# A change to a kernel

A Trainium2 kernel in raw Bass. Each change is traced through the code before it is run; then its result is given, and at the end why.

## The inputs

From the reference program:

~~~python
kernel_name = 'mk_seq_postln_d2_jaxref_r8_6c1e16'
~~~

The reference program's inputs, by name, type and shape:

~~~text
L0_attn_x: float32 [4, 512, 512]
L0_attn_A_log: float32 [512, 16]
L0_attn_D: float32 [512]
L0_attn_x_proj_w: float32 [48, 512]
L0_attn_dt_proj_w: float32 [512, 16]
L0_attn_dt_proj_b: float32 [512]
L0_ffn_router_w: float32 [512, 16]
L0_ffn_router_b: float32 [16]
L0_ffn_router_bias: float32 [16]
L0_ffn_ew1: float32 [16, 512, 128]
L0_ffn_eb1: float32 [16, 128]
L0_ffn_ew2: float32 [16, 512, 128]
L0_ffn_eb2: float32 [16, 128]
L0_ffn_ew3: float32 [16, 128, 512]
L0_ffn_eb3: float32 [16, 512]
L0_ffn_sw1: float32 [512, 256]
L0_ffn_sb1: float32 [256]
L0_ffn_sw2: float32 [512, 256]
L0_ffn_sb2: float32 [256]
L0_ffn_sw3: float32 [256, 512]
L0_ffn_sb3: float32 [512]
L1_attn_w_q: float32 [512, 512]
L1_attn_w_k: float32 [512, 512]
L1_attn_w_v: float32 [512, 512]
L1_attn_w_o: float32 [512, 512]
L1_ffn_w1: float32 [1792, 512]
L1_ffn_w1_scale: float32 [14, 4]
L1_ffn_w3: float32 [1792, 512]
L1_ffn_w3_scale: float32 [14, 4]
L1_ffn_w2: float32 [512, 1792]
L1_ffn_w2_scale: float32 [4, 14]
~~~

## The kernel

This version passes the check below. Parts that the changes do not touch are left out, as marked.

~~~python
from contextlib import ExitStack
import numpy as np
import concourse.bass as bass
from concourse import mybir
F32 = mybir.dt.float32
F32R = mybir.dt.float32r
ALU = mybir.AluOpType
ACT = mybir.ActivationFunctionType
AX = mybir.AxisListType
P = 128
BATCH, SEQ, DIM = 4, 512, 512
TOK = BATCH * SEQ
KC = DIM // P
TILES = TOK // P
NB = 512
BLOCKS = TOK // NB
PER_BLOCK = NB // P
STATE, RANK = 16, 16
EXPERTS, GROUPS, INTER = 16, 4, 128
MLPS = EXPERTS + 2
TOP = 2
TURN = 4
SORTED = -(-(TOP * TILES + EXPERTS - 1) // TURN) * TURN
WUP = 2 * KC * INTER
WN = WUP + DIM
HEADS, DK = 32, 16
GHEADS = P // DK
UNITS = BATCH * KC
# ... lines 29 to 35 left out
class Chain:
    def __init__(self, eng, sem):
        self.eng, self.sem, self.base, self.n = eng, sem, 0, 0
# ... lines 39 to 41 left out
    def settle(self):
        self.eng.wait_ge(self.sem, self.base + self.n)
    def enter(self, i, per):
        self.start, self.per = self.base + self.n, per
        self.base, self.n = self.start + i * per, 0
    def leave(self, times):
        assert self.n == self.per, (self.n, self.per)
        self.base, self.n = self.start + times * self.per, 0
# ... lines 50 to 63 left out
    def sb(name, shape, dt=F32):
        return ctx.enter_context(nc.sbuf_tensor(f"{tag}_{name}", shape, dt))
    def ps(name, shape):
        return ctx.enter_context(nc.psum_tensor(f"{tag}_{name}", shape, F32))
    def sem(name):
        sems.append(ctx.enter_context(nc.semaphore(f"{tag}_{name}")))
        return sems[-1]
# ... lines 71 to 74 left out
class Ahead:
    def __init__(self, nc, ctx, tag):
        sb, _, sem = scoped(nc, ctx, tag)
        self.raw = sb("raw", [P, KC * DIM])
        self.hi, self.lo = sb("hi", [P, KC * DIM], F32R), sb("lo", [P, KC * DIM], F32R)
        self.landed, self.hi_ready, self.lo_ready = sem("landed"), sem("hi_ready"), sem("lo_ready")
    def load(self, sp, src):
        sp.dma_start(self.raw[:].rearrange("p (c e) -> p c e", c=KC),
                     src.rearrange("(c p) e -> p c e", p=P)).then_inc(self.landed, 16)
    def split(self, pool):
        pool.wait_ge(self.landed, 16)
        pool.tensor_scalar(self.hi[:], self.raw[:], 1.0, 0.0, ALU.mult, ALU.add).then_inc(self.hi_ready, 1)
        pool.wait_ge(self.hi_ready, 1)
        pool.tensor_tensor(self.lo[:], self.raw[:], self.hi[:].bitcast(F32), ALU.subtract).then_inc(self.lo_ready, 1)
def three(pe, out, lh, ll, rh, rl, first, last):
    pe.matmul(out, lh, rh, start=first, stop=False)
    pe.matmul(out, lh, rl, start=False, stop=False)
    return pe.matmul(out, ll, rh, start=False, stop=last)
def ssm(nc, a, g):
    with ExitStack() as ctx:
        sb, ps, sem = scoped(nc, ctx, "ssm", reused=True)
# ... lines 96 to 105 stand in the diff
        alog = sb("alog", [P, KC, STATE])
        minus_a = sb("minus_a", [P, KC, STATE])
# ... lines 108 to 124 stand in the diff
        y = ps("y", [P, KC, NB])
        gaps, consts, zeroed, loaded, x_in = sem("gaps"), sem("consts"), sem("zeroed"), sem("loaded"), [sem(f"x_in{b}") for b in range(BATCH)]
        rows_ready, rows_copied, c_hi_ready, c_lo_ready = sem("rows_ready"), sem("rows_copied"), sem("c_hi_ready"), sem("c_lo_ready")
        stored, cleared, a_ready, d1_ready = [sem("stored0"), sem("stored1")], sem("cleared"), sem("a_ready"), sem("d1_ready")
# ... lines 129 to 145 stand in the diff
            sp.dma_start(wdt[:], a["dtprojT"]).then_inc(loaded, 16)
            sp.dma_start(dtb[:], a["dtb"]).then_inc(loaded, 16)
            sp.wait_ge(gaps, 1)
            for k in range(3):
                sp.dma_start(wx[:, :, k * GAP:k * GAP + STATE],
                             a["xprojT"].rearrange("(c p) r -> p c r", p=P)[:, :, k * STATE:(k + 1) * STATE]).then_inc(loaded, 16)
            sp.dma_start(alog[:], a["alog"].rearrange("(c p) n -> p c n", p=P)).then_inc(loaded, 16)
            sp.dma_start(d1[:], a["dcoef"]).then_inc(loaded, 16)
# ... lines 154 to 168 stand in the diff
                    sp.wait_ge(stored[b % 2], 32 * (b // 2 + 1))
                if n >= RING:
                    sp.wait_ge(dbx_ready, n - RING + 1)
                sp.dma_start(bbc[:, n % RING, :], g.brow_dram[m, b].partition_broadcast(P)).then_inc(b_in[n % RING], 16)
                if pooled(n):
                    if by_pool(n) >= RING:
# ... lines 175 to 214 stand in the diff
                                        bbc[:, n % RING, :].unsqueeze(1).to_broadcast([P, KC, NB]),
                                        ALU.mult).then_inc(dbx_ready, 1)
            def weigh_last(n):
                k = by_pool(n)
                pool.wait_ge(c_in[k % RING], 16 * (k // RING + 1))
                pool.wait_ge(h_ready, KC * (n + 1))
                if k >= 2:
# ... lines 222 to 244 stand in the diff
        def _(act):
            act.wait_ge(loaded, 112)
            nc.scalar.activation(minus_a[:], alog[:], ACT.Exp).then_inc(a_ready, 1)
            def copy_rows(b):
                act.wait_ge(rows_ready, b + 1)
                if b >= 2:
# ... lines 251 to 332 stand in the diff
            nc.vector.tensor_scalar(d1[:], d1[:], 1.0, None, ALU.add).then_inc(d1_ready, 1)
# ... lines 334 to 345 stand in the diff
                dve.wait_ge(c_ready, n + 1)
                if k >= 2:
                    dve.wait_ge(y_own, k - 1)
                nc.vector.tensor_tensor(hc[:, k % 2, :], cbc[:], h[:, n % 2, c, :], ALU.mult).then_inc(hc_ready, 1)
            def sums(b, c):
                if c < LAST:
                    dve.wait_ge(y_own, by_dve(STATE * (b + 1) - 1) + c + 1)
# ... lines 353 to 368 stand in the diff
                        else:
                            dve.wait_ge(hp_ready, by_pool(n - 1))
                    nc.vector.tensor_tensor_scan(h[:, n % 2, c, :], da[:, i % 2, :], dbx[:, n % 2, c, :], 0.0,
                                                 ALU.mult, ALU.add).then_inc(h_ready, 1)
                    if c:
# ... lines 374 to 385 stand in the diff
        def _(pe):
            def project_rows(b, c):
# ... lines 388 to 413 stand in the diff
                if n % STATE == 0:
# ... lines 415 to 429 stand in the diff
                    pe.matmul(y[:, c, :], g.ident[:], hp[:, k % 2, :], start=(m == 0),
                              stop=(m == STATE - 1)).then_inc(y_pool, 1)
                else:
                    k = by_dve(n) + c
                    pe.wait_ge(hc_ready, k + 1)
# ... lines 435 to 471 stand in the diff
    with ExitStack() as ctx:
        sb, ps, sem = scoped(nc, ctx, tag, reused=by_feature)
        stats = sb("stats", [P, TILES, 6])
        mv = sb("mv", [P, TILES, 2])
        std = sb("std", [P, TILES])
        rstd = sb("rstd", [P, TILES])
        eps = sb("eps", [P, 1])
        if quantise:
            amax, scale, inv = (sb(n, [P, TILES, KC]) for n in ("amax", "scale", "inv"))
            xq = sb("xq", [P, 2, DIM])
        RING = 4
        pr = [ps(f"pr{k}", [P, DIM]) for k in range(RING)] if by_feature else None
        pt = [ps(f"pt{k}", [P, KC, P]) for k in range(2)] if out is None else None
        x_ready = sem("x_ready")
        if by_feature:
            turned = sem("turned")
        if gather:
            GRING = 4
            rows = sb("rows", [P, GRING, TOP, DIM])
# ... lines 491 to 504 left out
        if gather:
            @block.gpsimd
            def _(pool):
                for t in range(TILES):
                    if t >= GRING:
                        pool.wait_ge(added, TOP * (t - GRING + 1))
                    for k in range(TOP):
                        nc.gpsimd.indirect_dma_start(rows[:, t % GRING, k, :], None, g.sorted_y,
                                                     bass.IndirectOffsetOnAxis(g.at[:, k, t:t + 1], 0)
                                                     ).then_inc(gathered[t % GRING], 16)
                ahead[1](pool)
        elif ahead:
            @block.gpsimd
            def _(pool):
                ahead[1](pool)
        @block.tensor
        def _(pe):
            def turn_in(t):
                if t >= RING:
                    pe.wait_ge(x_ready, t - RING + 1)
                for c in range(KC):
                    mm = pe.transpose(pr[t % RING][:, c * P:(c + 1) * P], g.XT[:, c, t * P:(t + 1) * P], g.ident[:])
# ... lines 527 to 530 left out
            for t in range(TILES + 1):
                if by_feature and 0 < t <= TILES - RING + 1:
                    turn_in(t + RING - 2)
                if t and out is None:
# ... lines 535 to 538 left out
                    for c in range(KC):
                        cols = slice(c * P, (c + 1) * P)
                        mm = pe.transpose(pt[m % 2][:, c, :], xq[:, m % 2, cols] if quantise else g.X[:, m, cols],
                                          g.ident[:])
                    mm.then_inc(x_turned, 1)
        @block.vector
        def _(dve):
# ... lines 546 to 548 left out
            def low_part(m):
                dve.wait_ge(hi_ready, m + 1)
                cols = slice(m * P, (m + 1) * P)
                nc.vector.tensor_tensor(g.XL[:, :, cols], pt[m % 2][:], g.XH[:, :, cols].bitcast(F32),
                                        ALU.subtract).then_inc(lo_ready, 1)
            def largest(m):
                dve.wait_ge(x_ready, m + 1)
                nc.vector.tensor_reduce(amax[:, m, :], g.X[:, m, :].rearrange("p (c k) -> p c k", k=P), AX.X,
                                        ALU.max, apply_absolute_value=True).then_inc(amax_ready, 1)
            def block_scale(m):
                dve.wait_ge(amax_ready, m + 1)
                nc.vector.tensor_scalar(scale[:, m, :], amax[:, m, :], 1.0 / FP8_MAX, 1e-12, ALU.mult,
                                        ALU.add).then_inc(scale_ready, 1)
            def inverse(m):
                dve.wait_ge(scale_ready, m + 1)
                nc.vector.reciprocal(inv[:, m, :], scale[:, m, :]).then_inc(inv_ready, 1)
            def quantised(m):
# ... lines 566 to 568 left out
                for c in range(KC):
                    cols = slice(c * P, (c + 1) * P)
                    nc.vector.tensor_scalar(xq[:, m % 2, cols], g.X[:, m, cols], inv[:, m, c:c + 1],
                                            scale[:, m, c:c + 1], ALU.mult, ALU.mult).then_inc(xq_ready, 1)
            def add_row(t, k):
# ... lines 574 to 577 left out
                nc.vector.scalar_tensor_tensor(out=g.Y[:, t, :], in0=rows[:, t % GRING, k, :],
                                               scalar=g.weight[:, k, t:t + 1], in1=g.Y[:, t, :],
                                               op0=ALU.mult, op1=ALU.add).then_inc(added, 1)
# ... lines 581 to 592 left out
            def centre(m):
                dve.wait_ge(rstd_ready, m + 1)
                nc.vector.tensor_scalar(g.X[:, m, :], source(m), mv[:, m, 0:1], rstd[:, m:m + 1], ALU.subtract,
# ... lines 596 to 600 left out
            elif quantise:
                stages = [(0, stats_of), (2, block_scale), (1, inverse_std), (0, variance), (2, inverse), (1, centre),
                          (2, quantised), (1, largest), (LAG, low_part)]
            elif out is None:
# ... lines 605 to 610 left out
        def _(act):
            act.wait_ge(eps_ready, 1)
            for t in range(TILES + LAG):
                if t >= LAG and out is None:
                    m = t - LAG
                    act.wait_ge(x_turned, m + 1)
                    nc.scalar.activation(g.XH[:, :, m * P:(m + 1) * P], pt[m % 2][:], ACT.Copy).then_inc(hi_ready, 1)
                if t < TILES:
                    act.wait_ge(var_ready, t + 1)
                    nc.scalar.activation(std[:, t:t + 1], mv[:, t, 1:2], ACT.Sqrt, bias=eps[:, 0:1]).then_inc(std_ready, 1)
                if quantise and 1 <= t <= TILES:
                    act.wait_ge(x_ready, t)
                    nc.scalar.activation(g.Y[:, t - 1, :], g.X[:, t - 1, :], ACT.Copy).then_inc(y_copied, 1)
        @block.sync
        def _(sp):
            if ahead:
                ahead[0](sp)
            if out is not None:
                rows = out.rearrange("(t p) d -> p t d", p=P)
                for t in range(0, TILES, 2):
                    sp.wait_ge(x_ready, t + 2)
                    sp.dma_start(rows[:, t:t + 2, :], g.X[:, t:t + 2, :]).then_inc(stored, 16)
# ... lines 633 to 640 left out
def shared_split(pool, g):
    pool.memset(g.router[:], 0.0).then_inc(g.router_pads, 1)
    for s in range(2):
        pool.wait_ge(g.shared_in[s], 16)
        pool.tensor_scalar(g.wh[s][:], g.raw[s][:, 0:WN], 1.0, 0.0, ALU.mult, ALU.add).then_inc(g.shared_hi, 1)
        pool.wait_ge(g.shared_hi, s + 1)
        pool.tensor_tensor(g.wl[s][:], g.raw[s][:, 0:WN], g.wh[s][:].bitcast(F32), ALU.subtract).then_inc(g.shared_lo, 1)
def route_and_share(nc, a, g):
    with ExitStack() as ctx:
        sb, ps, sem = scoped(nc, ctx, "route", reused=True)
# ... lines 651 to 654 left out
        b3 = sb("b3", [P, DIM])
        taken = 0
        def spare(shape):
            nonlocal taken
            n = int(np.prod(shape[1:]))
            flat = g.sums[0:shape[0], taken:taken + n]
# ... lines 661 to 669 left out
        one, two, three_ = (sb(n, [P, TILES]) for n in ("one", "two", "three"))
        gT = sb("gT", [P, TOK])
        upper, ones = sb("upper", [P, P]), sb("ones", [P, P])
        steps, before, tile_no = spare([P, TILES]), spare([P, EXPERTS, EXPERTS]), spare([P, SORTED])
# ... lines 674 to 679 left out
        at = spare([P, TOP, TILES])
# ... lines 681 to 686 left out
        py = [ps(f"py{k}", [P, DIM]) for k in range(PER_BLOCK)]
# ... lines 688 to 690 left out
        loaded, consts, pads = sem("loaded"), sem("consts"), sem("pads")
# ... lines 692 to 694 left out
        g_ready, u_ready, s_ready, hh_ready = sem("g_ready"), sem("u_ready"), sem("s_ready"), sem("hh_ready")
        h_ready, hl_ready, y_ready, y_added = sem("h_ready"), sem("hl_ready"), sem("y_ready"), sem("y_added")
        STEPS = 2 * BLOCKS
# ... lines 698 to 709 left out
        def _(pool):
            nc.gpsimd.memset(b3[:], 0.0).then_inc(pads, 1)
            nc.gpsimd.memset(ones[:], 1.0).then_inc(consts, 1)
            pool.wait_ge(consts, 1)
            nc.gpsimd.affine_select(out=upper[:], in_=ones[:], compare_op=ALU.is_gt, fill=0.0, base=0,
                                    pattern=[[1, P]], channel_multiplier=-1).then_inc(consts, 1)
# ... lines 716 to 781 left out
        def _(act):
# ... lines 783 to 790 left out
            for q in range(STEPS):
# ... lines 792 to 794 left out
                nc.scalar.activation(silu[:, q % 2, :], pg[q % 2][:], ACT.Silu,
                                     bias=g.raw[q // BLOCKS][:, WN:WN + 1]).then_inc(s_ready, 1)
# ... lines 797 to 801 left out
        def _(dve):
# ... lines 803 to 888 left out
            def add(q):
                for j in range(PER_BLOCK):
# ... lines 891 to 894 left out
                    base = g.X if q < BLOCKS else g.Y
# ... lines 896 to 901 left out
def sorted_experts(nc, a, g):
    with ExitStack() as ctx:
        sb, ps, sem = scoped(nc, ctx, "exp", reused=True)
# ... lines 905 to 913 left out
        py = [ps(f"py{k}", [P, DIM]) for k in range(2)]
        x_in, w_in = [sem(f"x_in{k}") for k in range(TURN)], [sem(f"w_in{k}") for k in range(TURN)]
# ... lines 916 to 918 left out
        x_turned, xl_ready, u_ready, h_ready = sem("x_turned"), sem("xl_ready"), sem("u_ready"), sem("h_ready")
# ... lines 920 to 1003 left out
        def _(act):
# ... lines 1005 to 1017 left out
            def gate(j, s):
                act.wait_ge(g_ready, j + 1)
                act.wait_ge(h_ready, j - 1 + AHEAD)
                nc.scalar.activation(silu[s % 2][:], pgu[s % 2][0][:, 0:P], ACT.Silu,
                                     bias=raw[s][:, WN:WN + 1]).then_inc(s_ready, 1)
# ... lines 1023 to 1052 left out
        sb, ps, sem = scoped(nc, ctx, "proj")
# ... lines 1054 to 1139 left out
def attend(nc, a, g):
    with ExitStack() as ctx:
        sb, ps, sem = scoped(nc, ctx, "att")
        SET = 4
        PAIRS = SET // 2
        ROWS = P // 2
        SETS = BATCH * HEADS // SET
        RING = 5
        STEPS = 4
        LEAD = 8
        TOTAL = SETS * STEPS
        TERMS = 3 * DK
        USED = TERMS + 2 * SET
# ... lines 1153 to 1170 left out
        minus_hi, minus_lo, max_turned, rows_ready, divided = (sem("minus_hi"), sem("minus_lo"), sem("max_turned"),
                                                               sem("rows_ready"), sem("divided"))
# ... lines 1173 to 1192 left out
        def load(sp, w):
# ... lines 1194 to 1197 left out
            for dst, which, parts in ((qs, 0, (0, 0, 1)), (ks, 1, (0, 1, 0))):
                for r, part in enumerate(parts):
                    src = g.qk_dram[which, part, unit, half * SET * DK:(half + 1) * SET * DK, :]
                    for k in range(2):
                        at = k * ROWS + r * DK
# ... lines 1203 to 1207 left out
        def load_max(sp, w):
            sp.wait_ge(rows_ready, w + 1)
            for k in range(2):
                at = k * ROWS + TERMS
# ... lines 1212 to 1215 left out
        def _(sp):
# ... lines 1217 to 1219 left out
            for slot in range(RING):
                for k in range(2):
                    at = k * ROWS + TERMS
# ... lines 1223 to 1232 left out
        def _(pool):
            nc.gpsimd.memset(select[:].bitcast(F32), 0.0).then_inc(selects, 1)
            for part in range(2):
                pool.wait_ge(selects, part + 1)
                nc.gpsimd.affine_select(out=select[:], in_=select[:].bitcast(F32), compare_op=ALU.not_equal, fill=1.0,
                                        base=-part * SET, pattern=[[-1, 2], [-2, PAIRS], [0, NB]],
                                        channel_multiplier=1).then_inc(selects, 1)
            g.wo.split(pool)
        @block.tensor
        def _(pe):
# ... lines 1243 to 1252 left out
            def first(step, pair):
# ... lines 1254 to 1259 left out
                for k in range(2):
                    m = 4 * step + 2 * pair + k
                    at = slice(k * ROWS, k * ROWS + TERMS)
# ... lines 1263 to 1271 left out
            def second(step, pair):
# ... lines 1273 to 1278 left out
                for k in range(2):
                    at = slice(k * ROWS, k * ROWS + USED)
# ... lines 1281 to 1327 left out
        def _(act):
            def exps(step, pair):
# ... lines 1330 to 1333 left out
                nc.scalar.activation(prob[step % 2][:, js, :], p_second[second_place(step, pair) % 2][:], ACT.Exp,
                                     scale=DK ** -0.5).then_inc(exp_done, 1)
            def copy_rows(w):
                act.wait_ge(max_turned, w + 1)
                if w >= 2:
                    act.wait_ge(m_in[(w - 2) % RING], 32 * ((w - 2) // RING + 1))
                nc.scalar.activation(rows[w % 2][:], p_second[maxima_place(w) % 2][0:2 * SET, 0, :],
                                     ACT.Copy).then_inc(rows_ready, 1)
# ... lines 1342 to 1357 left out
        def _(dve):
# ... lines 1359 to 1376 left out
            def divide(s):
# ... lines 1378 to 1384 left out
                tile, at = s // per * PER_BLOCK, s % per * SET * DK
# ... lines 1386 to 1409 left out
        sb, ps, sem = scoped(nc, ctx, "wo")
# ... lines 1411 to 1455 left out
class PairWeights:
    PAIR = 2 * P
    W13 = KC * 2 * PAIR
    WN = W13 + 2 * DIM
    PIECE = 512
    PIECES = WN // PIECE
    def __init__(self, nc, ctx, a):
        sb, _, sem = scoped(nc, ctx, "pairs")
# ... lines 1464 to 1479 left out
    def scale(self, pool, p):
# ... lines 1481 to 1486 left out
    def split(self, pool, p):
        s = p % 2
        for k in range(self.PIECES):
            at = slice(k * self.PIECE, (k + 1) * self.PIECE)
# ... lines 1491 to 1497 left out
def quantised_mlp(nc, a, g, out):
    with ExitStack() as ctx:
        sb, ps, sem = scoped(nc, ctx, "ffn")
        f = g.pair_weights
        PAIR, W13, wh, wl = f.PAIR, f.W13, f.wh, f.wl
        STEPS = FPAIRS * TILES
        LAST = STEPS - TILES
        EARLY = 8
# ... lines 1506 to 1509 left out
        scale = sb("scale", [P, 2])
# ... lines 1511 to 1520 left out
        py = [ps(f"py{k}", [P, DIM]) for k in range(2)]
        g_ready, s_ready, h_ready = sem("g_ready"), sem("s_ready"), sem("h_ready")
# ... lines 1523 to 1683 left out
    g.sorted_x = nc.dram_tensor("sorted_x", [SORTED * P, DIM], F32, kind="Internal").ap()
    g.sorted_y = nc.dram_tensor("sorted_y", [SORTED * P, DIM], F32, kind="Internal").ap()
    with ExitStack() as ctx:
        sb, _, sem = scoped(nc, ctx, "all")
        g.ident = sb("ident", [P, P])
        g.gate = sb("gate", [P, MLPS, TILES])
        g.weight, g.at = sb("weight", [P, TOP, TILES]), sb("at", [P, TOP, TILES], mybir.dt.int32)
        g.owner = sb("owner", [1, SORTED], mybir.dt.int32)
        sums = sb("sums", [P, KC * TOK])
        g.sums = sums
        g.XT = sums[:].rearrange("p (c t) -> p c t", c=KC)
        g.Y = sums[:].rearrange("p (t d) -> p t d", t=TILES)
        g.X = sb("X", [P, TILES, DIM])
# ... lines 1697 to 1787 left out
~~~

## The check

Each version is built for the chip and then run in the instruction-level simulator with its race detector on. The run must end, and the outputs must be finite and agree with the reference within bounds. A version can fail by a data race, a semaphore race, a deadlock, NaN or inf, wrong values, a read of memory that it has not written, or a refusal by the build. The simulator fills memory that was never written with NaN and refuses most reads of bytes that still belong to an earlier tile. The race detector takes semaphore waits and drains, with what follows from them, as order. Queue order serves between TensorE's matmuls and transposes, except in the row-tile case below; on another engine it does not order a compute instruction's write after an earlier compute instruction's read, whatever the distance. It also counts as data races, when nothing orders them, two engines on one PSUM bank and 32-partition quadrant, reads included; two matmuls from different row tiles of one tiling mode into one bank and quadrant; and two Pool instructions in which different Q7 cores both read or both write the same 16 partitions, the cores being counted from each operand's start partition. A wait on an engine's compute instruction covers its earlier compute instructions. Most reads of SBUF or PSUM bytes last written under another tensor's name are refused, padding included.

## Change 1, to the kernel above

~~~diff
--- before.py
+++ after.py
@@ -96,10 +96,10 @@
         GAP = 32
         ROWS = 2 * GAP + STATE
         AT_B, AT_C = slice(GAP, GAP + STATE), slice(2 * GAP, 2 * GAP + STATE)
+        AT_LO, BOTH = slice(3 * GAP, 3 * GAP + STATE), slice(2 * GAP, 4 * GAP)
         RING = 4
         STEPS = BATCH * STATE
         LAST = KC - 1
-        CLEARS = SORTED // BATCH
         wx = sb("wx", [P, KC, ROWS])
         wdt = sb("wdt", [RANK, DIM])
         dtb = sb("dtb", [P, KC])
@@ -108,17 +108,18 @@
         d1 = sb("d1", [P, KC])
         zero = sb("zero", [P, DIM])
         rows = sb("rows", [ROWS, 2, NB])
-        c_hi, c_lo = (sb(n, [ROWS, 2, NB], F32R) for n in ("c_hi", "c_lo"))
-        sel = sb("sel", [ROWS, STATE, P], F32R)
+        c_parts = sb("c_parts", [P, BATCH, NB], F32R)
+        sel = sb("sel", [P, STATE, P], F32R)
         dt, u = (sb(n, [P, 2, KC, NB]) for n in ("dt", "u"))
-        mag, pos, nrest, ln = (g.X[:, k * KC:(k + 1) * KC, :] for k in range(4))
+        ln = sb("ln", [P, KC, NB])
+        mag = g.X[:, 0:2 * KC, :].rearrange("p (s c) t -> p s c t", s=2)
+        pos = g.X[:, 2 * KC:4 * KC, :].rearrange("p (s c) t -> p s c t", s=2)
         bbc = sb("bbc", [P, RING, NB])
         cbs = sb("cbs", [P, RING, NB])
         dbx = sb("dbx", [P, 2, KC, NB])
         h = sb("h", [P, 2, KC, NB])
         hc = sb("hc", [P, 2, NB])
         hp = sb("hp", [P, 2, NB])
-        mask_of = sb("mask", [P, 2, NB])
         da = ps("da", [P, 2, NB])
         cbc = ps("cbc", [P, NB])
         aux = ps("aux", [P, NB])
@@ -129,17 +130,21 @@
         z_ready, mag_ready, pos_ready, e_ready = sem("z_ready"), sem("mag_ready"), sem("pos_ready"), sem("e_ready")
         one_ready, nrest_ready, ln_ready = sem("one_ready"), sem("nrest_ready"), sem("ln_ready")
         mask_ready, masked, dt_summed, dt_ready, u_ready = sem("mask_ready"), sem("masked"), sem("dt_summed"), sem("dt_ready"), sem("u_ready")
+        pos0_ready, rest0_ready, low0_ready, part0_ready = sem("pos0_ready"), sem("rest0_ready"), sem("low0_ready"), sem("part0_ready")
+        masked0, dt0_ready, u0_ready = sem("masked0"), sem("dt0_ready"), sem("u0_ready")
         b_in, c_in = [sem(f"b_in{k}") for k in range(RING)], [sem(f"c_in{k}") for k in range(RING)]
-        dbx_ready, h_ready, hc_ready, hp_ready = sem("dbx_ready"), sem("h_ready"), sem("hc_ready"), sem("hp_ready")
+        dbx0_ready, dbx_ready, h_ready, hc_ready, hp_ready = sem("dbx0_ready"), sem("dbx_ready"), sem("h_ready"), sem("hc_ready"), sem("hp_ready")
         y_own, y_pool, y_read = sem("y_own"), sem("y_pool"), sem("y_read")
         da_ready, c_ready = sem("da_ready"), sem("c_ready")
         block = ctx.enter_context(nc.Block())
         def pooled(n):
-            return n % STATE not in (9, 10, 11, 13)
+            return n // STATE == BATCH - 1 or n % STATE not in (5, 6)
         def by_pool(n):
             return sum(pooled(k) for k in range(n))
         def by_dve(n):
             return KC * n - by_pool(n)
+        def made(b, c):
+            return KC * (b - 1) + c + 1
         @block.sync
         def _(sp):
             sp.dma_start(g.XT[:, :, 0:NB], a["xT"].rearrange("(c p) t -> p c t", p=P)[:, :, 0:NB]).then_inc(x_in[0], 16)
@@ -154,15 +159,11 @@
             for b in range(1, BATCH):
                 sp.dma_start(g.XT[:, :, b * NB:(b + 1) * NB],
                              a["xT"].rearrange("(c p) t -> p c t", p=P)[:, :, b * NB:(b + 1) * NB]).then_inc(x_in[b], 16)
-            sp.wait_ge(zeroed, 1)
             def store_rows(b):
                 sp.wait_ge(rows_copied, b + 1)
                 sp.dma_start(g.brow_dram[:, b, :], rows[AT_B, b % 2, :]).then_inc(stored[b % 2], 16)
                 sp.dma_start(g.crow_dram[:, b, :], rows[AT_C, b % 2, :]).then_inc(stored[b % 2], 16)
             store_rows(0)
-            for b in range(BATCH):
-                at = g.sorted_x.rearrange("(t p) d -> p t d", p=P)[:, b * CLEARS:(b + 1) * CLEARS, :]
-                sp.dma_start(at, zero[:].unsqueeze(1).to_broadcast([P, CLEARS, DIM])).then_inc(cleared, 16)
             for n in range(STEPS):
                 b, m = n // STATE, n % STATE
                 if m == 0:
@@ -175,40 +176,51 @@
                         sp.wait_ge(hp_ready, by_pool(n) - RING + 1)
                     sp.dma_start(cbs[:, by_pool(n) % RING, :], g.crow_dram[m, b].partition_broadcast(P)
                                  ).then_inc(c_in[by_pool(n) % RING], 16)
-                if m == 5 and b + 1 < BATCH:
-                    store_rows(b + 1)
-            sp.wait_ge(cleared, 16 * BATCH)
+                if n == 1:
+                    store_rows(1)
+                if m == 9 and b + 2 < BATCH:
+                    store_rows(b + 2)
+                if n == RING:
+                    sp.wait_ge(zeroed, 1)
+                if RING <= n < RING + SORTED:
+                    sp.dma_start(g.sorted_x.rearrange("(t p) d -> p t d", p=P)[:, n - RING, :], zero[:]).then_inc(cleared, 16)
+            sp.wait_ge(cleared, 16 * SORTED)
         @block.gpsimd
         def _(pool):
             nc.gpsimd.memset(wx[:], 0.0).then_inc(gaps, 1)
-            nc.gpsimd.memset(zero[:], 0.0).then_inc(zeroed, 1)
             nc.gpsimd.memset(sel[:].bitcast(F32), 0.0).then_inc(consts, 1)
+            nc.gpsimd.memset(c_parts[:].bitcast(F32), 0.0).then_inc(consts, 1)
             nc.gpsimd.memset(g.ident[:], 0.0).then_inc(consts, 1)
-            pool.wait_ge(consts, 2)
-            nc.gpsimd.affine_select(out=sel[AT_C], in_=sel[AT_C].bitcast(F32), compare_op=ALU.not_equal, fill=1.0, base=0,
-                                    pattern=[[-1, STATE], [0, P]], channel_multiplier=1).then_inc(consts, 1)
             pool.wait_ge(consts, 3)
             nc.gpsimd.affine_select(out=g.ident[:], in_=g.ident[:], compare_op=ALU.not_equal, fill=1.0, base=0,
                                     pattern=[[-1, P]], channel_multiplier=1).then_inc(consts, 1)
-            def mask(b, c):
-                pool.wait_ge(nrest_ready, KC * b + c + 1)
+            pool.wait_ge(consts, 4)
+            nc.gpsimd.affine_select(out=sel[AT_C], in_=sel[AT_C].bitcast(F32), compare_op=ALU.not_equal, fill=1.0, base=0,
+                                    pattern=[[-1, STATE], [0, P]], channel_multiplier=1).then_inc(consts, 1)
+            pool.wait_ge(consts, 5)
+            nc.gpsimd.affine_select(out=sel[AT_LO], in_=sel[AT_LO].bitcast(F32), compare_op=ALU.not_equal, fill=1.0, base=0,
+                                    pattern=[[-1, STATE], [0, P]], channel_multiplier=1).then_inc(consts, 1)
+            pool.wait_ge(consts, 6)
+            nc.gpsimd.memset(zero[:], 0.0).then_inc(zeroed, 1)
+            def masked_ln(b, c):
+                pool.wait_ge(mask_ready, made(b, c))
                 pool.wait_ge(ln_ready, b + 1)
-                nc.gpsimd.tensor_scalar(mask_of[:, c % 2, :], nrest[:, c, :], -float(2 ** 23), 1.0, ALU.mult,
-                                        ALU.min).then_inc(mask_ready, 1)
-            def masked_ln(b, c):
-                pool.wait_ge(mask_ready, KC * b + c + 1)
-                nc.gpsimd.tensor_tensor(ln[:, c, :], ln[:, c, :], mask_of[:, c % 2, :], ALU.mult).then_inc(masked, 1)
+                nc.gpsimd.tensor_tensor(ln[:, c, :], ln[:, c, :], dt[:, b % 2, c, :], ALU.mult).then_inc(masked, 1)
             def scaled_x(b, c):
-                pool.wait_ge(dt_ready, KC * b + c + 1)
+                pool.wait_ge(dt_ready, made(b, c))
                 pool.wait_ge(x_in[b], 16)
-                if b >= 2:
-                    pool.wait_ge(dbx_ready, STATE * (b - 1))
                 nc.gpsimd.tensor_tensor(u[:, b % 2, c, :], dt[:, b % 2, c, :], g.XT[:, c, b * NB:(b + 1) * NB],
                                         ALU.mult).then_inc(u_ready, 1)
+            def first_inputs():
+                pool.wait_ge(b_in[0], 16)
+                for c in range(KC):
+                    pool.wait_ge(u0_ready, c + 1)
+                    mul = nc.gpsimd.tensor_tensor(dbx[:, 0, c, :], u[:, 0, c, :], bbc[:, 0, :], ALU.mult)
+                    mul.then_inc(dbx0_ready if c < LAST else dbx_ready, 1)
             def inputs(n):
                 pool.wait_ge(b_in[n % RING], 16 * (n // RING + 1))
                 if n % STATE == 0:
-                    pool.wait_ge(u_ready, KC * (n // STATE + 1))
+                    pool.wait_ge(u_ready, made(n // STATE, LAST))
                 if n >= 2:
                     pool.wait_ge(h_ready, KC * (n - 1))
                 nc.gpsimd.tensor_tensor(dbx[:, n % 2], u[:, n // STATE % 2],
@@ -222,23 +234,20 @@
                     pool.wait_ge(y_pool, k - 1)
                 nc.gpsimd.tensor_tensor(hp[:, k % 2, :], cbs[:, k % RING, :], h[:, n % 2, LAST, :],
                                         ALU.mult).then_inc(hp_ready, 1)
-            for c in range(KC):
-                mask(0, c)
-                masked_ln(0, c)
-            for c in range(KC):
-                scaled_x(0, c)
             for n in range(STEPS):
                 b, m = n // STATE, n % STATE
-                inputs(n)
+                if n == 0:
+                    first_inputs()
+                else:
+                    inputs(n)
                 if n >= 2 and pooled(n - 2):
                     weigh_last(n - 2)
                 if b + 1 < BATCH:
-                    if m in (10, 11):
-                        for c in range(2 * (m - 10), 2 * (m - 10) + 2):
-                            mask(b + 1, c)
-                            masked_ln(b + 1, c)
-                    if m >= 12:
-                        scaled_x(b + 1, m - 12)
+                    if m in (7, 8):
+                        masked_ln(b + 1, 2 * (m - 7))
+                        masked_ln(b + 1, 2 * (m - 7) + 1)
+                    if m in (11, 12, 13, 15):
+                        scaled_x(b + 1, (11, 12, 13, 15).index(m))
             weigh_last(STEPS - 2)
             weigh_last(STEPS - 1)
         @block.scalar
@@ -251,82 +260,97 @@
                     act.wait_ge(stored[b % 2], 32 * (b // 2))
                     act.wait_ge(z_ready, KC * (b - 1))
                 nc.scalar.activation(rows[:, b % 2, :], aux[0:ROWS, :], ACT.Copy).then_inc(rows_copied, 1)
-            def copy_c(b):
-                if b >= 2:
-                    act.wait_ge(c_ready, STATE * (b - 1))
-                nc.scalar.activation(c_hi[AT_C, b % 2, :], aux[AT_C, :], ACT.Copy).then_inc(c_hi_ready, 1)
             def z_of(b, c):
-                return y[:, c, :] if b == 0 else aux[:]
+                return y[:, c, :] if b < 2 else aux[:]
             def magnitude(b, c):
                 act.wait_ge(z_ready, KC * b + c + 1)
-                if b:
-                    act.wait_ge(dt_summed, KC * b)
-                nc.scalar.activation(mag[:, c, :], z_of(b, c), ACT.Abs, bias=dtb[:, c:c + 1]).then_inc(mag_ready, 1)
+                if b == 2:
+                    act.wait_ge(low0_ready, c + 1)
+                    act.wait_ge(ln_ready, 1)
+                if b > 2:
+                    act.wait_ge(dt_summed, made(b - 2, c))
+                nc.scalar.activation(mag[:, b % 2, c, :], z_of(b, c), ACT.Abs, bias=dtb[:, c:c + 1]).then_inc(mag_ready, 1)
             def positive(b, c):
-                nc.scalar.activation(pos[:, c, :], z_of(b, c), ACT.Relu, bias=dtb[:, c:c + 1]).then_inc(pos_ready, 1)
+                act.wait_ge(z_ready, KC * b + c + 1)
+                if b == 2:
+                    act.wait_ge(part0_ready, c + 1)
+                if b > 2:
+                    act.wait_ge(dt_summed, made(b - 2, c))
+                nc.scalar.activation(pos[:, b % 2, c, :], z_of(b, c), ACT.Relu, bias=dtb[:, c:c + 1]).then_inc(pos_ready, 1)
             def exponential(b, c):
                 act.wait_ge(mag_ready, KC * b + c + 1)
-                nc.scalar.activation(mag[:, c, :], mag[:, c, :], ACT.Exp, scale=-1.0).then_inc(e_ready, 1)
+                nc.scalar.activation(mag[:, b % 2, c, :], mag[:, b % 2, c, :], ACT.Exp, scale=-1.0).then_inc(e_ready, 1)
             def one(b, c):
                 act.wait_ge(e_ready, KC * b + c + 1)
-                nc.scalar.activation(ln[:, c, :], mag[:, c, :], ACT.Identity, bias=1.0).then_inc(one_ready, 1)
+                if b == 1:
+                    act.wait_ge(dt0_ready, c + 1)
+                else:
+                    act.wait_ge(dt_summed, made(b - 1, c))
+                nc.scalar.activation(ln[:, c, :], mag[:, b % 2, c, :], ACT.Identity, bias=1.0).then_inc(one_ready, 1)
             def negative_rest(b, c):
-                act.wait_ge(one_ready, KC * b + c + 1)
-                nc.scalar.activation(nrest[:, c, :], ln[:, c, :], ACT.Identity, bias=1.0, scale=-1.0).then_inc(nrest_ready, 1)
+                act.wait_ge(one_ready, made(b, c))
+                if b >= 2:
+                    act.wait_ge(dbx_ready, STATE * (b - 1))
+                nc.scalar.activation(u[:, b % 2, c, :], ln[:, c, :], ACT.Identity, bias=1.0, scale=-1.0).then_inc(nrest_ready, 1)
+            def mask(b, c):
+                act.wait_ge(nrest_ready, made(b, c))
+                if b == 2:
+                    act.wait_ge(da_ready, KC * STATE)
+                    act.wait_ge(u0_ready, c + 1)
+                if b > 2:
+                    act.wait_ge(da_ready, KC * STATE * (b - 1))
+                    act.wait_ge(u_ready, made(b - 2, c))
+                nc.scalar.activation(dt[:, b % 2, c, :], u[:, b % 2, c, :], ACT.Sign, scale=-1.0).then_inc(mask_ready, 1)
             def logarithm(b):
-                act.wait_ge(nrest_ready, KC * (b + 1))
-                nc.scalar.activation(ln[:], mag[:], ACT.Ln, bias=1.0).then_inc(ln_ready, 1)
+                act.wait_ge(e_ready, KC * (b + 1))
+                if b:
+                    act.wait_ge(nrest_ready, made(b, LAST))
+                nc.scalar.activation(ln[:], mag[:, b % 2], ACT.Ln, bias=1.0).then_inc(ln_ready, 1)
             def copy_dt(b, c):
-                act.wait_ge(dt_summed, KC * b + c + 1)
-                if b >= 2:
-                    act.wait_ge(da_ready, KC * STATE * (b - 1))
-                    act.wait_ge(u_ready, KC * (b - 1))
-                nc.scalar.activation(dt[:, b % 2, c, :], dt_sum(b, c), ACT.Copy).then_inc(dt_ready, 1)
-            def dt_sum(b, c):
-                return y[:, c, :] if b == 0 else aux[:]
+                act.wait_ge(dt_summed, made(b, c))
+                nc.scalar.activation(dt[:, b % 2, c, :], aux[:], ACT.Copy).then_inc(dt_ready, 1)
             copy_rows(0)
-            copy_c(0)
             for c in range(KC):
                 magnitude(0, c)
-                positive(0, c)
+                exponential(0, c)
+            logarithm(0)
+            copy_rows(1)
             for c in range(KC):
-                exponential(0, c)
-            for c in range(KC):
-                one(0, c)
-                negative_rest(0, c)
-            logarithm(0)
-            for c in range(KC):
-                copy_dt(0, c)
+                magnitude(1, c)
+                positive(1, c)
             for i in range(STEPS * KC):
                 n, c = i // KC, i % KC
-                b, m = n // STATE, n % STATE
+                b, j = n // STATE, i % (STATE * KC)
                 if i >= 2:
                     act.wait_ge(h_ready, i - 1)
                 if i == 0:
                     act.wait_ge(a_ready, 2)
-                if m == 0:
-                    act.wait_ge(dt_ready, KC * b + c + 1)
+                if n == 0:
+                    act.wait_ge(dt0_ready, c + 1)
+                elif n % STATE == 0:
+                    act.wait_ge(dt_ready, made(b, c))
                 nc.scalar.activation(da[:, i % 2, :], dt[:, b % 2, c, :], ACT.Exp,
-                                     scale=minus_a[:, c, m:m + 1]).then_inc(da_ready, 1)
+                                     scale=minus_a[:, c, n % STATE:n % STATE + 1]).then_inc(da_ready, 1)
+                if b + 2 < BATCH:
+                    if j == 8:
+                        copy_rows(b + 2)
+                    if j in (13, 17, 21, 25):
+                        magnitude(b + 2, (j - 13) // 4)
+                    if j in (14, 18, 22, 26):
+                        positive(b + 2, (j - 14) // 4)
                 if b + 1 < BATCH:
-                    if m == 1 and c == 0:
-                        copy_rows(b + 1)
-                    if m == 1 and c == 1:
-                        copy_c(b + 1)
-                    if 2 <= m < 2 + KC and c == 1:
-                        magnitude(b + 1, m - 2)
-                    if 2 <= m < 2 + KC and c == 2:
-                        positive(b + 1, m - 2)
-                    if m == 6:
-                        exponential(b + 1, c)
-                    if m == 7:
-                        one(b + 1, c)
-                    if m == 8:
-                        negative_rest(b + 1, c)
-                    if m == 9 and c == 0:
+                    if j < 4:
+                        exponential(b + 1, j)
+                    if 4 <= j < 8:
+                        one(b + 1, j - 4)
+                    if 9 <= j < 13:
+                        negative_rest(b + 1, j - 9)
+                    if j == 15:
                         logarithm(b + 1)
-                    if 11 <= m < 11 + KC and c == 3:
-                        copy_dt(b + 1, m - 11)
+                    if j in (16, 19, 20, 23):
+                        mask(b + 1, (16, 19, 20, 23).index(j))
+                    if j in (35, 40, 46, 51):
+                        copy_dt(b + 1, (35, 40, 46, 51).index(j))
         @block.vector
         def _(dve):
             dve.wait_ge(loaded, 112)
@@ -334,12 +358,40 @@
             dve.wait_ge(a_ready, 1)
             nc.vector.tensor_scalar(minus_a[:], minus_a[:], -1.0, None, ALU.mult).then_inc(a_ready, 1)
             dve.wait_ge(d1_ready, 1)
-            def low_c(b):
+            def split_c(b):
+                dve.wait_ge(rows_copied, b + 1)
+                dve.wait_ge(consts, 3)
+                nc.vector.tensor_scalar(c_parts[AT_C, b, :], aux[AT_C, :], 1.0, 0.0, ALU.mult, ALU.add).then_inc(c_hi_ready, 1)
                 dve.wait_ge(c_hi_ready, b + 1)
-                if b >= 2:
-                    dve.wait_ge(c_ready, STATE * (b - 1))
-                nc.vector.tensor_tensor(c_lo[AT_C, b % 2, :], aux[AT_C, :], c_hi[AT_C, b % 2, :].bitcast(F32),
+                nc.vector.tensor_tensor(c_parts[AT_LO, b, :], aux[AT_C, :], c_parts[AT_C, b, :].bitcast(F32),
                                         ALU.subtract).then_inc(c_lo_ready, 1)
+            def positive0(c):
+                dve.wait_ge(mag_ready, c + 1)
+                nc.vector.tensor_scalar(pos[:, 0, c, :], y[:, c, :], dtb[:, c:c + 1], 0.0, ALU.add,
+                                        ALU.max).then_inc(pos0_ready, 1)
+            def rest0(c):
+                dve.wait_ge(e_ready, c + 1)
+                nc.vector.tensor_scalar(h[:, 0, c, :], mag[:, 0, c, :], 1.0, -1.0, ALU.add, ALU.add).then_inc(rest0_ready, 1)
+            def low0(c):
+                dve.wait_ge(rest0_ready, c + 1)
+                nc.vector.tensor_tensor(h[:, 1, c, :], mag[:, 0, c, :], h[:, 0, c, :], ALU.subtract).then_inc(low0_ready, 1)
+            def part0(c):
+                dve.wait_ge(low0_ready, c + 1)
+                dve.wait_ge(pos0_ready, c + 1)
+                nc.vector.tensor_tensor(h[:, 1, c, :], h[:, 1, c, :], pos[:, 0, c, :], ALU.add).then_inc(part0_ready, 1)
+            def masked_ln0(c):
+                dve.wait_ge(ln_ready, 1)
+                dve.wait_ge(rest0_ready, c + 1)
+                nc.vector.scalar_tensor_tensor(out=ln[:, c, :], in0=h[:, 0, c, :], scalar=0.0, in1=ln[:, c, :],
+                                               op0=ALU.is_gt, op1=ALU.mult).then_inc(masked0, 1)
+            def sum0(c):
+                dve.wait_ge(masked0, c + 1)
+                dve.wait_ge(part0_ready, c + 1)
+                nc.vector.tensor_tensor(dt[:, 0, c, :], h[:, 1, c, :], ln[:, c, :], ALU.add).then_inc(dt0_ready, 1)
+            def scaled_x0(c):
+                dve.wait_ge(dt0_ready, c + 1)
+                dve.wait_ge(x_in[0], 16)
+                nc.vector.tensor_tensor(u[:, 0, c, :], dt[:, 0, c, :], g.XT[:, c, 0:NB], ALU.mult).then_inc(u0_ready, 1)
             def weigh(n, c):
                 k = by_dve(n) + c
                 dve.wait_ge(h_ready, KC * n + c + 1)
@@ -353,16 +405,38 @@
                 else:
                     dve.wait_ge(y_pool, by_pool(STATE * (b + 1)))
                 xs = g.XT[:, c, b * NB:(b + 1) * NB]
-                dve.wait_ge(u_ready, KC * (b + 1))
+                if b:
+                    dve.wait_ge(u_ready, made(b, LAST))
+                else:
+                    dve.wait_ge(u0_ready, KC)
                 nc.vector.scalar_tensor_tensor(out=xs, in0=xs, scalar=d1[:, c:c + 1], in1=y[:, c, :],
                                                op0=ALU.mult, op1=ALU.add).then_inc(y_read, 1)
-            low_c(0)
+            split_c(0)
+            for c in range(KC):
+                positive0(c)
+            for c in range(KC):
+                rest0(c)
+                low0(c)
+            for c in range(KC):
+                part0(c)
+            for c in range(KC):
+                masked_ln0(c)
+                sum0(c)
+                scaled_x0(c)
+            split_c(1)
             for n in range(STEPS):
+                b, m = n // STATE, n % STATE
                 for c in range(KC):
                     i = n * KC + c
                     dve.wait_ge(da_ready, i + 1)
-                    if c == 0:
+                    if n == 0 and c < LAST:
+                        dve.wait_ge(dbx0_ready, c + 1)
+                    elif c == 0 or n == 0:
                         dve.wait_ge(dbx_ready, n + 1)
+                    if n == 0:
+                        dve.wait_ge(masked0, KC)
+                    if n == 1:
+                        dve.wait_ge(dt0_ready, KC)
                     if n >= 2:
                         if c < LAST or not pooled(n - 2):
                             dve.wait_ge(hc_ready, by_dve(n - 2) + c + 1)
@@ -374,12 +448,12 @@
                         weigh(n, c - 1)
                     elif n and not pooled(n - 1):
                         weigh(n - 1, LAST)
-                    if n % STATE == 1 and c == 3 and n + STATE < STEPS:
-                        low_c(n // STATE + 1)
-                    if n >= STATE and n % STATE == 0 and c:
-                        sums(n // STATE - 1, c - 1)
-                    if n >= STATE and n % STATE == 2 and c == 0:
-                        sums(n // STATE - 1, LAST)
+                    if m == 2 and c == 1 and b + 2 < BATCH:
+                        split_c(b + 2)
+                    if b and m == 0 and c:
+                        sums(b - 1, c - 1)
+                    if b and m == 2 and c == 0:
+                        sums(b - 1, LAST)
             for c in range(KC):
                 sums(BATCH - 1, c)
         @block.tensor
@@ -388,26 +462,34 @@
                 if c == 0:
                     pe.wait_ge(x_in[b], 16)
                     if b:
-                        pe.wait_ge(dt_ready, KC * b)
+                        pe.wait_ge(rows_copied, b)
+                        pe.wait_ge(c_lo_ready, b)
+                    if b > 2:
+                        pe.wait_ge(dt_ready, made(b - 2, LAST))
                 mm = pe.matmul(aux[0:ROWS, :], wx[:, c, :], g.XT[:, c, b * NB:(b + 1) * NB], start=(c == 0),
                                stop=(c == KC - 1))
                 if c == KC - 1:
                     mm.then_inc(rows_ready, 1)
             def project_z(b, c):
                 pe.wait_ge(rows_copied, b + 1)
-                if b:
+                if b == 1:
+                    pe.wait_ge(mag_ready, c + 1)
+                    pe.wait_ge(pos0_ready, c + 1)
+                if b >= 2:
                     pe.wait_ge(c_lo_ready, b + 1)
-                    pe.wait_ge(pos_ready, KC * b + c)
-                out = y[:, c, :] if b == 0 else aux[:]
+                    pe.wait_ge(pos_ready, KC * (b - 1) + c)
+                out = y[:, c, :] if b < 2 else aux[:]
                 pe.matmul(out, wdt[:, c * P:(c + 1) * P], rows[0:RANK, b % 2, :], start=True, stop=True).then_inc(z_ready, 1)
             def sum_dt(b, c):
-                pe.wait_ge(pos_ready, KC * (b + 1))
-                pe.wait_ge(masked, KC * b + c + 1)
-                out = y[:, c, :] if b == 0 else aux[:]
-                if b:
-                    pe.wait_ge(dt_ready, KC * b + c)
-                for k, part in enumerate((mag, nrest, ln, pos)):
-                    mm = pe.matmul(out, g.ident[:], part[:, c, :], start=(k == 0), stop=(k == 3))
+                pe.wait_ge(pos_ready, made(b, c))
+                pe.wait_ge(masked, made(b, c))
+                pe.wait_ge(nrest_ready, made(b, c))
+                if c or b == BATCH - 1:
+                    pe.wait_ge(dt_ready, made(b, c) - 1)
+                else:
+                    pe.wait_ge(pos_ready, made(b + 1, LAST))
+                for k, part in enumerate((mag[:, b % 2], u[:, b % 2], pos[:, b % 2], ln)):
+                    mm = pe.matmul(aux[:], g.ident[:], part[:, c, :], start=(k == 0), stop=(k == 3))
                 mm.then_inc(dt_summed, 1)
             def spread(n):
                 b = n // STATE
@@ -415,15 +497,15 @@
                     pe.wait_ge(c_lo_ready, b + 1)
                 if n:
                     pe.wait_ge(hc_ready, by_dve(n))
-                pe.matmul(cbc[:], sel[AT_C, n % STATE, :], c_hi[AT_C, b % 2, :], start=True, stop=False)
-                pe.matmul(cbc[:], sel[AT_C, n % STATE, :], c_lo[AT_C, b % 2, :], start=False, stop=True).then_inc(c_ready, 1)
+                pe.matmul(cbc[:], sel[BOTH, n % STATE, :], c_parts[BOTH, b, :], start=True, stop=True).then_inc(c_ready, 1)
             def gather(n, c):
                 b, m = n // STATE, n % STATE
                 if m == 0:
                     if b:
                         pe.wait_ge(y_read, KC * (b - 1) + c + 1)
                     else:
-                        pe.wait_ge(dt_ready, c + 1)
+                        pe.wait_ge(mag_ready, KC + c + 1)
+                        pe.wait_ge(pos_ready, made(1, c))
                 if c == LAST and pooled(n):
                     k = by_pool(n)
                     pe.wait_ge(hp_ready, k + 1)
@@ -435,37 +517,34 @@
                     pe.matmul(y[:, c, :], g.ident[:], hc[:, k % 2, :], start=(m == 0),
                               stop=(m == STATE - 1)).then_inc(y_own, 1)
             pe.wait_ge(loaded, 112)
-            pe.wait_ge(consts, 4)
-            for c in range(KC):
-                project_rows(0, c)
-            for c in range(KC):
-                project_z(0, c)
-            for c in range(KC):
-                sum_dt(0, c)
+            pe.wait_ge(consts, 6)
+            for b in range(2):
+                for c in range(KC):
+                    project_rows(b, c)
+                for c in range(KC):
+                    project_z(b, c)
             spread(0)
             for n in range(STEPS):
                 b, m = n // STATE, n % STATE
                 for c in range(LAST):
-                    if c == LAST - 1:
-                        ahead = n + 1 < STEPS and pooled(n)
-                        if ahead:
-                            spread(n + 1)
+                    if c == LAST - 1 and pooled(n) and n + 1 < STEPS:
+                        spread(n + 1)
                     gather(n, c)
                     if n >= 2 and c == 0 and pooled(n - 2):
                         gather(n - 2, LAST)
-                    if b + 1 < BATCH:
+                    if b + 2 < BATCH:
                         if m == 0:
-                            project_rows(b + 1, c)
-                        if 2 <= m < 2 + KC and c == 0:
-                            project_z(b + 1, m - 2)
-                        if 11 <= m < 11 + KC and c == 0:
-                            sum_dt(b + 1, m - 11)
+                            project_rows(b + 2, c)
+                        if m == 1 and c == 0:
+                            project_rows(b + 2, LAST)
+                        if 2 <= m < 2 + KC and c == 1:
+                            project_z(b + 2, m - 2)
+                    if b + 1 < BATCH and (m, c) in ((7, 1), (8, 2), (10, 0), (11, 1)):
+                        sum_dt(b + 1, ((7, 1), (8, 2), (10, 0), (11, 1)).index((m, c)))
                 if not pooled(n):
                     if n + 1 < STEPS:
                         spread(n + 1)
                     gather(n, LAST)
-                if m == 0 and b + 1 < BATCH:
-                    project_rows(b + 1, LAST)
             gather(STEPS - 2, LAST)
             gather(STEPS - 1, LAST)
 def normalise(nc, g, tag, by_feature, out=None, quantise=False, gather=False, ahead=None):
~~~

### Trace

1. Hunks in order.
- Constants: `AT_LO` is partitions 96–111, `BOTH` is 64–127; `CLEARS` goes.
- Buffers: `c_parts [128,4,512]` replaces `c_hi/c_lo`; `sel` gets 128 partitions; `ln` is its own tensor; `mag`, `pos` get two slots in `g.X`; `mask_of`, `nrest` go.
- Eight new semaphores; unpooled steps become m=5,6 of batches 0–2; `made(b,c)=4(b-1)+c+1`.
- SP: clears become one DMA per step; `store_rows` moves.
- Pool: new constants order, `first_inputs`, reworked `masked_ln`, `scaled_x`.
- ACT: `mask` by `Sign` into `dt`, negative rest into `u`; projections run two batches ahead.
- DVE: `split_c`; batch-0 softplus with `h` as scratch; new scan and `sums` waits.
- PE: new waits; one-matmul `spread`; new schedule.

2. Constants. Three memsets bring `consts` to 3; the selects on `ident`, `sel[AT_C]`, `sel[AT_LO]` bring 4, 5, 6, each behind a wait on the one before. `zero` follows `pool.wait_ge(consts, 6)`, so no two Q7 cores meet unordered on partitions 64–79 or 96–111. Who writes partitions 80–95 and 112–127 that `BOTH` reads? The memsets of `sel[:]` and `c_parts[:]`, under those names, with zeros. `split_c` waits `consts, 3` and PE waits `consts, 6`. The product is hi plus lo of row m. On a float32r operand holding float32-memset zeros, the Trainium skill does not say; this stays a build risk.

3. `split_c` operands. Inputs are one PSUM tensor and one SBUF tensor, both starting at 64; the output starts at 96, a quadrant start. The Trainium skill, VectorE: DVE Perf Modes, says the back end compares start partitions among SBUF inputs, and there is only one. Each batch owns a slot of `c_parts`, which makes the dropped `c_ready` waits unnecessary; `spread` waits `c_lo_ready, b+1`.

4. Bank `aux`, in sequence. `project_rows(0)`; `copy_rows(0)`; `split_c(0)` waits `rows_copied 1`; `project_rows(1)` waits `rows_copied 1`, `c_lo_ready 1`; likewise 2 for batch 2. `pos_ready` counts 1–4 for batch 1, 5–8 for batch 2. `project_z(2,c)` waits `c_lo_ready 3` and `pos_ready 4+c`, which is `positive(2,c-1)` and covers the earlier `magnitude`. `sum_dt(1,0)` waits `made(2,3)=8`; `sum_dt(1,c)` waits `dt_ready c`. `project_rows(3)` waits `dt_ready 4`; `sum_dt(2,0)` waits `pos_ready 12`; `sum_dt(3,0)` waits `dt_ready 8`. Every PE write follows the last reader.

5. Banks `y`. `positive0(c)` waits `mag_ready c+1`, so ACT leaves bank c before DVE enters. `project_z(1,c)` waits both readers. `gather(0,c)` waits `mag_ready 5+c` and `pos_ready c+1`, the batch-1 reads. PSUM stays 2+1+1+4 banks.

6. Overwrites on ACT, which need waits even on one engine.
- `mag[0,c]` by batch 2: readers `logarithm(0)`, `rest0`, `low0`; waits `ln_ready 1`, `low0_ready c+1`.
- `mag[1,c]`, `pos[1,c]` by batch 3: `dt_summed made(1,c)`; that matmul waited `masked`, which waited `ln_ready 2`, covering `one(1,c)` and `logarithm(1)`.
- `pos[0,c]`: `part0_ready c+1`.
- `ln` by `one(1,c)`: `dt0_ready c+1`; later batches `dt_summed`. `logarithm(b)` waits `nrest_ready made(b,3)`.
- `u` by `negative_rest(2)`, `(3)`: `dbx_ready` 16 and 32; `first_inputs` gives exactly one increment for n=0.
- `dt` by `mask(2,c)`: `da_ready 64`, `u0_ready`; `mask(3,c)`: `da_ready 128`, `u_ready made(1,c)`. `copy_dt` follows `masked_ln` through `dt_summed`.
- `rows` slot: `copy_rows(2)` waits `stored[0] 32`, `z_ready 4`; `copy_rows(3)` waits `stored[1] 32`, `z_ready 8`.
None lacks a chain.

7. Pool and DVE. `scaled_x` lost its `dbx_ready` wait; is `u` still safe? It waits `dt_ready`, behind `copy_dt`, `sum_dt` and `mask`, its two readers. Scan n=0 overwrites `h[0]` after `masked0 4`, which covers `low0`; n=1 overwrites `h[1]` after `dt0_ready 4`. Scans 0–2 wait `dbx0_ready c+1`, scan 3 `dbx_ready 1`. `inputs(1)` reads all of `u[0]`, and Pool already waited `u0_ready 4`. `sums` waits `u0_ready 4`, then 4, 8, 12 of `u_ready`, the totals produced.

8. Values. Batch 0: rest=(e+1)-1, dt=(e-rest)+pos+ln·(rest>0). Later batches: e+nrest+pos+ln·sign(-nrest), with -nrest≥0, so the mask is 0 or 1, as with the old `min`. Accumulation into `y[3]` near the unpooled steps runs 3,5,4,6,7, with m=0 first under `start`; the sum is unchanged.

9. Progress, batch 0, with i the ACT/DVE index. `copy_rows(2)` at j=8 needs `project_rows(2,3)` after `gather(1,0)`, which needs scan 5. `split_c(2)` follows scan 9. `project_z(2,0)` follows `gather(2,1)`, needing scan 10; its reader sits at j=13. `project_z(2,3)` needs scan 22 and `positive` at j=22; its reader is j=25. Masks finish at j=23; Pool `masked_ln` at m=7 needs only `h_ready 24`. `sum_dt(1,0)` at (7,1) needs scan 30 and j=26. `sum_dt(1,1)` follows `gather(8,2)`, needing `da` 35, issued before `copy_dt` at j=35. `copy_dt` at j=40 needs that sum, then `da` 41 feeds `gather(10,0)`. j=46 needs scan 41; (11,1) needs scan 46; j=51 follows. `scaled_x` at m=11,12,13,15 needs j=35,40,46,51. Each wait points backward.

10. Unpooled steps and later batches. `spread(6)` waits `hc_ready by_dve(6)`, including `weigh(5,3)` after scan 24, which needs `c_ready 6` and `gather(5,1)`, both earlier on PE. Batch 1: `exponential(2,j)` finds `mag_ready 9+j` met in batch 0; `project_rows(3,3)` at n=17 precedes j=8. Batch 2 ends at `e_ready 16`, `ln_ready 4`, `dt_ready 12`. Batch 3 is all pooled, so the two closing `weigh_last` and `gather` calls match.

11. SP. `SORTED` is ceil(47/4)·4=48; clears run n=4..51 on distinct tiles after `zeroed 1`, and the final wait is the full 768. `stored[0]` gets its second pair at n=9, behind `rows_copied 3`, itself behind ACT's wait for 32; `stored[1]` at n=25, after SP's wait at n=16 and ACT's. No wait can be met by a mixture of batches.

12. Space. SBUF loses 8+4 KiB and gains 8+8 KiB, net 4 KiB per partition; the allocations in lines 1697–1787 are left out, so neither that total nor the semaphore total can be formed.

13. Weighing. No unordered access, mixed wait or cycle was found. What remains is possible build refusal: float32r zero padding, the shifted output, or space. The riskiest access is the shared use of `aux` by PE, ACT and DVE, closed, among other waits, by `pe.wait_ge(pos_ready, made(b + 1, LAST))` and `dve.wait_ge(rows_copied, b + 1)`. The forecast is a pass.

Verdict before the run: it passes the check (chance of passing: 77 in 100).

### Result

The version passed the check. It also gave the right result on a Trainium2 chip.

## Why change 1 passed

A near version failed with a data race:

~~~text
PsumBankConflict: PSUM bank conflict (core 0): DVE READ(ssm_aux) and the earlier Activation READ(ssm_aux) both use PSUM bank 3, partitions 64-95, and nothing orders them: the earlier instruction is Activation instruction #2 and engine DVE is only synchronized with Activation instructions through #1.
Prior Instruction I-893 : ACT Activation wait:S[ssm_rows_ready]>=1 out=[dt.float32@ssm_rows_set:[[1024, 80], [1, 512]]] in=[dt.float32@ssm_aux_set:[[512, 80], [1, 512]], 0, 1, 0] func=ActivationFunctionType.Copy  update:S[ssm_rows_copied]++1
[cut]
~~~

From that version to this one:

~~~diff
--- before.py
+++ after.py
@@ -360,5 +360,5 @@
             dve.wait_ge(d1_ready, 1)
             def split_c(b):
-                dve.wait_ge(rows_ready, b + 1)
+                dve.wait_ge(rows_copied, b + 1)
                 dve.wait_ge(consts, 3)
                 nc.vector.tensor_scalar(c_parts[AT_C, b, :], aux[AT_C, :], 1.0, 0.0, ALU.mult, ALU.add).then_inc(c_hi_ready, 1)
@@ -367,5 +367,5 @@
                                         ALU.subtract).then_inc(c_lo_ready, 1)
             def positive0(c):
-                dve.wait_ge(z_ready, c + 1)
+                dve.wait_ge(mag_ready, c + 1)
                 nc.vector.tensor_scalar(pos[:, 0, c, :], y[:, c, :], dtb[:, c:c + 1], 0.0, ALU.add,
                                         ALU.max).then_inc(pos0_ready, 1)
~~~

The new DVE readers of PSUM are the weak place. `split_c` reads `aux[AT_C, :]`, partitions 64–79, while `copy_rows` on ACT reads `aux[0:ROWS, :]`, partitions 0–79. Both touch quadrant 64–95 of one bank.

The deciding rule comes from the check and from the Trainium skill, PSUM — Partial Sum Buffer: two engines on one bank and quadrant collide, even when both only read, and colliding reads return wrong data. The message agrees.

In the near version `split_c` waited `rows_ready, b + 1`. That orders DVE after the matmul only, and ACT is released by the same increment. The message names the pair: I-893, the Copy that increments `rows_copied`, is Activation instruction #2. DVE was synchronised only through #1, the `Exp` behind `a_ready`. `dve.wait_ge(rows_copied, b + 1)` puts DVE after the copy. Before the change, `low_c` was protected by waiting on `c_hi_ready`, an ACT increment issued after `copy_rows`.

The second hunk is the same hazard on `y`. With `z_ready`, `positive0(c)` could read `y[:, c, :]` together with `magnitude(0, c)`; `dve.wait_ge(mag_ready, c + 1)` separates them. That conflict is likely but not run, since the message reports `aux` first.

The trace in hindsight. The forecast was right. Steps 4 and 5 decided it, finding `rows_copied` and `mag_ready` as the waits separating ACT and DVE on `aux` and `y`; step 13 named the first. Step 4 closed on writes after readers without stating the read-against-read rule.

Step 12's "loses 8+4 KiB and gains 8+8 KiB, net 4 KiB" recounts correctly: `sel` keeps 8 KiB per partition; `c_hi`, `c_lo`, `mask_of` free 4+4+4, `c_parts`, `ln` take 8+8, so the figure stands.

Step 12 rested on left-out allocations. The build settles space, semaphore count, float32r zero padding and the output at partition 96; the chip run gave the right result.

To carry over. When a change moves a PSUM read to a second engine, check that semaphore waits or drains, with what follows from them, order it against the other engine's read of that bank and quadrant; two readers that both wait only on the same matmul's increment, as in the near version, are not ordered by it.
